# A change to a kernel

A Trainium2 kernel in Tile for eight cores. Each change is traced through the code before it is run; then its result is given, and at the end why.

## The inputs

From the reference program:

~~~python
kernel_name = 'mk_adj_preln_d4_adj_r2_e48ccd'
~~~

The reference program's inputs, by name, type and shape, before any split over the cores:

~~~text
x: bfloat16 [4096, 128]
adj: bfloat16 [4096, 4096]
L0_gnn_W_in: bfloat16 [128, 128]
L0_gnn_W_out: bfloat16 [128, 128]
L2_gnn_weight: bfloat16 [256, 128]
L3_gnn_W: bfloat16 [128, 128]
L3_gnn_b: bfloat16 [128]
~~~

## The kernel

This version passes the check below.

~~~python
from concourse import mybir
from concourse.masks import make_identity
BF = mybir.dt.bfloat16
F32 = mybir.dt.float32
ALU = mybir.AluOpType
ACT = mybir.ActivationFunctionType
CORES = ("core_a", "core_b", "hbm")
G = [list(range(8))]
EPS = 1e-5
def input_shard_spec():
    return {"x": (CORES, None), "adj": (CORES, None)}
def kernel(tc, ins, outs):
    nc = tc.nc
    x, adj, out = ins["x"], ins["adj"], outs[0]
    from contextlib import ExitStack
    with ExitStack() as ctx:
        sb = ctx.enter_context(tc.sbuf_pool(name="sb", bufs=1))
        wk = ctx.enter_context(tc.sbuf_pool(name="wk", bufs=3))
        ps = ctx.enter_context(tc.psum_pool(name="ps", bufs=1))
        A0 = [sb.tile([128, 512], BF, name=f"A0_{b}") for b in range(4)]
        A = [None] + [sb.tile([128, 4, 512], BF, name=f"A{s}") for s in range(1, 8)]
        AT = [sb.tile([128, 2, 512], BF, name=f"AT{j}") for j in range(16)]
        xs = sb.tile([128, 4, 128], BF, name="xs")
        wio = sb.tile([128, 256], BF, name="wio")
        wa = sb.tile([128, 128], BF, name="wa")
        wb = sb.tile([128, 128], BF, name="wb")
        w3 = sb.tile([128, 128], BF, name="w3")
        b3 = sb.tile([128, 128], BF, name="b3")
        ones = sb.tile([128, 128], BF, name="ones")
        ftp = [sb.tile([128, 2, 128], BF, name=f"ftp{h}") for h in range(2)]
        ident = sb.tile([128, 128], BF, name="ident")
        ctx.enter_context(tc.manual_schedule(engines={mybir.EngineType.PE, mybir.EngineType.DVE, mybir.EngineType.Activation, mybir.EngineType.SP, mybir.EngineType.Pool}))
        nc.scalar.preload_act_table(ACT.Sqrt)
        make_identity(nc, ident[:])
        nc.sync.dma_start(out=xs[:], in_=x.rearrange("(p b) f -> p b f", b=4))
        av = adj.rearrange("(p b) j -> p b j", b=4)
        for b in range(4):
            nc.sync.dma_start(out=A0[b][:], in_=av[:, b, 0:512])
            if b == 1:
                nc.sync.dma_start(out=wio[:, 0:128], in_=ins["L0_gnn_W_in"][:, :])
                nc.sync.dma_start(out=wio[:, 128:256], in_=ins["L0_gnn_W_out"][:, :])
        for s in range(1, 8):
            nc.sync.dma_start(out=A[s][:], in_=av[:, :, s * 512:(s + 1) * 512])
        nc.sync.dma_start(out=wa[:], in_=ins["L2_gnn_weight"][0:128, :])
        nc.sync.dma_start(out=wb[:], in_=ins["L2_gnn_weight"][128:256, :])
        nc.sync.dma_start(out=w3[:], in_=ins["L3_gnn_W"][:, :])
        nc.gpsimd.memset(b3[:], 0.0)
        nc.sync.dma_start(out=b3[0:1, :], in_=ins["L3_gnn_b"][None, :])
        nc.gpsimd.memset(ones[:], 1.0)
        for h in range(2):
            nc.gpsimd.memset(ftp[h][:], 0.0)
        warm = sb.tile([128, 512], BF, name="warm")
        nc.vector.memset(warm[:], 0.0)
        def bank(tag, bufs, shape=(128, 512), dt=F32):
            return ps.tile(list(shape), dt, name=tag, tag=tag, bufs=bufs)
        def keep_warm(n, cols=512):
            dump = bank("misc", 2)
            for _ in range(n):
                nc.tensor.matmul(dump[:, 0:cols], warm[:, 0:128], warm[:, 0:cols], start=True, stop=True)
        keep_warm(5)
        gall = sb.tile([128, 8, 516], BF, name="gall")
        rs0 = [sb.tile([128, 8, 258], BF, name=f"rs0_{h}") for h in range(2)]
        rs1 = [sb.tile([128, 8, 128], BF, name=f"rs1_{c}") for c in range(4)]
        h2a = [sb.tile([128, 8, 128], BF, name=f"h2a_{c}") for c in range(4)]
        h3a = [sb.tile([128, 8, 128], BF, name=f"h3a_{c}") for c in range(4)]
        x1a = [sb.tile([128, 8, 128], BF, name=f"x1a_{c}") for c in range(4)]
        fin = [sb.tile([128, 8, 256], BF, name=f"fin_{c}") for c in range(5)]
        bufs = [gall, *rs0, *rs1, *h2a, *h3a, *x1a, *fin]
        nsem = len(bufs)
        gi = sb.tile([128, 4, 129], BF, name="gi")
        go = sb.tile([128, 4, 129], BF, name="go")
        snd0 = [sb.tile([128, 8, 2, 129], BF, name=f"snd0_{h}") for h in range(2)]
        snd1 = [sb.tile([128, 8, 128], BF, name=f"snd1_{c}") for c in range(4)]
        h1 = [sb.tile([128, 128], BF, name=f"h1_{b}") for b in range(4)]
        h2 = [sb.tile([128, 128], BF, name=f"h2_{c}") for c in range(4)]
        h2T = [sb.tile([128, 128], BF, name=f"h2T_{c}") for c in range(4)]
        h3 = [sb.tile([128, 128], BF, name=f"h3_{c}") for c in range(4)]
        x1s = [sb.tile([128, 128], BF, name=f"x1s_{c}") for c in range(4)]
        xo = [sb.tile([128, 2, 128], BF, name=f"xo_{c}") for c in range(5)]
        xp = [sb.tile([128, 128], F32, name=f"xp_{b}") for b in range(4)]
        x1 = [sb.tile([128, 128], F32, name=f"x1_{b}") for b in range(4)]
        x2 = [sb.tile([128, 128], F32, name=f"x2_{b}") for b in range(4)]
        x3p = [sb.tile([128, 2, 128], F32, name=f"x3_{h}") for h in range(2)]
        x3 = [x3p[b // 2][:, b % 2, :] for b in range(4)]
        eps = sb.tile([128, 1], F32, name="eps")
        nc.vector.memset(eps[:], EPS)
        def layernorm_relu(dst, src):
            st = wk.tile([128, 6], F32, name="st", bufs=4)
            mv = wk.tile([128, 2], F32, name="mv", bufs=4)
            rstd = wk.tile([128, 1], F32, name="rstd", bufs=4)
            r = wk.tile([128, 128], F32, name="r", bufs=4)
            def variance():
                nc.vector.bn_aggr(mv[:], st[:])
                nc.scalar.activation(rstd[:], mv[:, 1:2], ACT.Sqrt, bias=eps[:])
            return [lambda: nc.vector.bn_stats(st[:], src),
                    variance,
                    lambda: nc.vector.tensor_scalar(r[:], src, mv[:, 0:1], 0.0, ALU.subtract, ALU.max),
                    lambda: nc.vector.reciprocal(rstd[:], rstd[:]),
                    lambda: nc.vector.tensor_scalar(dst, r[:], rstd[:], None, ALU.mult)]
        def weave(first, second=(), lag=0):
            first, second = list(first), list(second)
            for i in range(max(len(first), lag + len(second))):
                if i < len(first):
                    first[i]()
                if 0 <= i - lag < len(second):
                    second[i - lag]()
        h0 = sb.tile([128, 4, 128], BF, name="h0")
        h0T = sb.tile([128, 4, 128], BF, name="h0T")
        nc.vector.memset(gi[:, :, 128:129], 1.0)
        nc.vector.memset(go[:, :, 128:129], 1.0)
        st0 = wk.tile([128, 4, 6], F32, name="st0", bufs=1)
        mv0 = wk.tile([128, 4, 2], F32, name="mv0", bufs=1)
        rs = wk.tile([128, 4], F32, name="rs", bufs=1)
        nm = wk.tile([128, 2], F32, name="nm", bufs=1)
        r0 = wk.tile([128, 2, 128], F32, name="r0", bufs=1)
        for b in range(4):
            nc.vector.bn_stats(st0[:, b, :], xs[:, b, :])
        for b in range(4):
            nc.vector.bn_aggr(mv0[:, b, :], st0[:, b, :])
        nc.scalar.activation(rs[:], mv0[:, :, 1:2].rearrange("p b o -> p (b o)"), ACT.Sqrt, bias=eps[:])
        for b in range(2):
            nc.vector.tensor_scalar(r0[:, b, :], xs[:, b, :], mv0[:, b, 0:1], 0.0, ALU.subtract, ALU.max)
        nc.vector.reciprocal(rs[:], rs[:])
        nc.vector.scalar_tensor_tensor(nm[:], mv0[:, 2:4, 0:1].rearrange("p b o -> p (b o)"), -1.0, rs[:, 2:4], ALU.mult, ALU.mult)
        for b in range(2):
            nc.vector.tensor_scalar(h0[:, b, :], r0[:, b, :], rs[:, b:b + 1], None, ALU.mult)
        for b in range(2, 4):
            nc.scalar.activation(h0[:, b, :], xs[:, b, :], ACT.Relu, bias=nm[:, b - 2:b - 1], scale=rs[:, b:b + 1])
        def tile_of(s, bq, b):
            return A[s][:, b, bq:512:4] if s else A0[b][:, bq:512:4]
        def project(h):
            pt = bank("misc", 2, (128, 256), BF)
            for k in range(2):
                nc.tensor.transpose(pt[:, k * 128:(k + 1) * 128], h0[:, 2 * h + k, :], ident[:])
            nc.vector.tensor_copy(h0T[:, 2 * h:2 * h + 2, :], pt[:].rearrange("p (b f) -> p b f", b=2))
        def project2(h):
            pg = bank("med", 2)
            for k in range(2):
                nc.tensor.matmul(pg[:, k * 256:(k + 1) * 256], h0T[:, 2 * h + k, :], wio[:], start=True, stop=True)
            v = pg[:].rearrange("p (k w f) -> p k w f", k=2, w=2)
            nc.vector.tensor_copy(go[:, 2 * h:2 * h + 2, 0:128], v[:, :, 1, :])
            nc.scalar.copy(gi[:, 2 * h:2 * h + 2, 0:128], v[:, :, 0, :])
        with tc.collective(replica_groups=G, shared_outs=[t[:] for t in bufs], sems=nsem) as cc:
            sem = dict(zip([id(t) for t in bufs], cc.sems))
            def bcast(dst, src, part=slice(0, 128), **how):
                inc = cc.remote_dma_broadcast_einops(dst[part, :, :], src, remote_sem=sem[id(dst)], **how)
                cc.wait_inc(sem[id(dst)], inc, acquire=[dst[:]])
            AG = dict(repeat="R p f -> S p R f")
            A2A = dict(rearrange="R p S f -> S p R f")
            def partials(s, hb):
                pc = bank("med", 2, (128, 2, 129))
                for bb in range(2):
                    for b in range(4):
                        nc.tensor.matmul(pc[:, bb, :], tile_of(s, 2 * hb + bb, b), go[:, b, :], start=b == 0, stop=b == 3)
                if s == 7 and hb == 1:
                    nc.scalar.copy(snd0[hb][:, s, :, :], pc[:])
                else:
                    nc.vector.tensor_copy(snd0[hb][:, s, :, :], pc[:])
            def transposes(s, hb, eng):
                tp = bank("big", 4, (128, 2, 512), BF)
                for bb in range(2):
                    for b in range(4):
                        nc.tensor.transpose(tp[:, bb, b * 128:(b + 1) * 128], tile_of(s, 2 * hb + bb, b), ident[:])
                if eng == "v":
                    nc.vector.tensor_copy(AT[2 * s + hb][:], tp[:])
                else:
                    nc.scalar.copy(AT[2 * s + hb][:], tp[:])
            tp0 = [bank("big", 4, (128, 2, 512), BF) for _ in range(2)]
            for b in range(4):
                for bq in range(4):
                    nc.tensor.transpose(tp0[bq // 2][:, bq % 2, b * 128:(b + 1) * 128], tile_of(0, bq, b), ident[:])
            project(0)
            project(1)
            project2(0)
            project2(1)
            for hb in range(2):
                nc.scalar.copy(AT[hb][:], tp0[hb][:])
            transposes(1, 0, "s")
            transposes(1, 1, "s")
            bcast(gall, gi[:].rearrange("p b f -> p (b f)"), **AG)
            for s in range(8):
                if s > 5:
                    transposes(2, s - 6, "s")
                for hb in range(2):
                    partials(s, hb)
            for hb in range(2):
                bcast(rs0[hb], snd0[hb][:].rearrange("p s b f -> p s (b f)"), **A2A)
            def at(j, lo, hi):
                return AT[j // 2][:, j % 2, lo:hi]
            rsum = sb.tile([128, 4, 129], F32, name="rsum")
            d0 = sb.tile([128, 4], F32, name="d0")
            inv0 = sb.tile([128, 4], F32, name="inv0")
            inv1 = sb.tile([128, 4], F32, name="inv1")
            z = sb.tile([128, 4], F32, name="z")
            def l0_sum(h):
                t4 = wk.tile([128, 4, 258], BF, name="t4", bufs=2)
                t2 = wk.tile([128, 2, 258], BF, name="t2", bufs=2)
                nc.vector.tensor_add(t4[:], rs0[h][:, 0:4, :], rs0[h][:, 4:8, :])
                nc.vector.tensor_add(t2[:], t4[:, 0:2, :], t4[:, 2:4, :])
                nc.vector.tensor_add(rsum[:, 2 * h:2 * h + 2, :].rearrange("p b f -> p (b f)"), t2[:, 0, :], t2[:, 1, :])
            def l1_degrees():
                degc = rsum[:, :, 128:129].rearrange("p b o -> p (b o)")
                nc.gpsimd.tensor_scalar(z[:], degc, 0.0, None, ALU.is_equal)
                nc.gpsimd.tensor_add(inv1[:], degc, z[:])
                nc.vector.reciprocal(inv1[:], inv1[:])
                nc.gpsimd.tensor_scalar(z[:], z[:], -1.0, 1.0, ALU.mult, ALU.add)
                nc.gpsimd.tensor_mul(inv1[:], inv1[:], z[:])
            for i in range(10):
                transposes(3 + i // 2, i % 2, "s" if i % 2 else "v")
                if i == 6:
                    l0_sum(0)
            l0_sum(1)
            degc = rsum[:, :, 128:129].rearrange("p b o -> p (b o)")
            nc.vector.scalar_tensor_tensor(d0[:], degc, 0.0, degc, ALU.is_le, ALU.max)
            nc.vector.reciprocal(inv0[:], d0[:])
            nc.vector.scalar_tensor_tensor(xp[0][:], rsum[:, 0, 0:128], inv0[:, 0:1], xs[:, 0, :], ALU.mult, ALU.add)
            for b in range(1, 4):
                nc.gpsimd.tensor_scalar(xp[b][:], rsum[:, b, 0:128], inv0[:, b:b + 1], None, ALU.mult)
                nc.gpsimd.tensor_add(xp[b][:], xp[b][:], xs[:, b, :])
            acc = []
            rd = [wk.tile([128, 1], F32, name="rd", bufs=4) for _ in range(4)]
            rd1 = [wk.tile([128, 1], F32, name="rd1", bufs=4) for _ in range(4)]
            for b in range(4):
                acc.append(bank("big", 4, (128, 129)) if b < 2 else bank("med", 2, (128, 129)))
                for j in range(32):
                    nc.tensor.matmul(acc[b][:], at(j, b * 128, (b + 1) * 128), gall[:, j // 4, (j % 4) * 129:(j % 4 + 1) * 129],
                                     start=j == 0, stop=j == 31)
            def row_degree(b):
                deg = acc[b][:, 128:129]
                return [lambda: nc.vector.tensor_scalar(rd1[b][:], deg, 0.0, None, ALU.is_le),
                        lambda: nc.vector.scalar_tensor_tensor(rd[b][:], deg, 1.0, rd1[b][:], ALU.mult, ALU.max),
                        lambda: nc.vector.reciprocal(rd[b][:], rd[b][:])]
            for f in row_degree(0):
                f()
            for b in range(4):
                nc.vector.scalar_tensor_tensor(x1[b][:], acc[b][:, 0:128], rd[b][:], xp[b][:], ALU.mult, ALU.add)
                weave(layernorm_relu(h1[b][:], x1[b][:]), row_degree(b + 1) if b < 3 else (), 1)
            l1_degrees()
            def l1_mm(pbs, c, b):
                for s in range(8):
                    nc.tensor.matmul(pbs[s // 4][:, s % 4 * 128:(s % 4 + 1) * 128], tile_of(s, c, b), h1[b][:],
                                     start=b == 0 and s % 4 == 0, stop=b == 3, skip_group_check=True)
            def l1_send(pbs, c):
                for hs in range(2):
                    dst = snd1[c][:, hs * 4:hs * 4 + 4, :]
                    src = pbs[hs][:].rearrange("p (s f) -> p s f", s=4)
                    if hs == 0 and c != 2:
                        nc.vector.tensor_copy(dst, src)
                    else:
                        nc.scalar.copy(dst, src)
                bcast(rs1[c], snd1[c][:], **A2A)
            def l1_sum(c):
                sm = bank("misc", 2, (128, 128))
                for r in range(8):
                    nc.tensor.matmul(sm[:], ident[:], rs1[c][:, r, :], start=r == 0, stop=r == 7)
                return [lambda: nc.vector.scalar_tensor_tensor(x2[c][:], sm[:], inv1[:, c:c + 1], x1[c][:], ALU.mult, ALU.add),
                        *layernorm_relu(h2[c][:], x2[c][:]),
                        lambda: bcast(h2a[c], h2[c][:], **AG)]
            def l1_sum_vector(c):
                u4 = wk.tile([128, 4, 128], BF, name="u4", bufs=1)
                u2 = wk.tile([128, 2, 128], BF, name="u2", bufs=1)
                u1 = wk.tile([128, 128], F32, name="u1", bufs=1)
                return [lambda: nc.vector.tensor_add(u4[:], rs1[c][:, 0:4, :], rs1[c][:, 4:8, :]),
                        lambda: nc.vector.tensor_add(u2[:], u4[:, 0:2, :], u4[:, 2:4, :]),
                        lambda: nc.vector.tensor_add(u1[:], u2[:, 0, :], u2[:, 1, :]),
                        lambda: nc.vector.scalar_tensor_tensor(x2[c][:], u1[:], inv1[:, c:c + 1], x1[c][:], ALU.mult, ALU.add),
                        *layernorm_relu(h2[c][:], x2[c][:]),
                        lambda: bcast(h2a[c], h2[c][:], **AG)]
            def l2_own(c):
                tr = bank("med", 2, (128, 128), BF)
                nc.tensor.transpose(tr[:], h2[c][:], ident[:])
                nc.scalar.copy(h2T[c][:], tr[:])
            ROWS = [(128, slice(0, 128), slice(b, b + 1)) for b in range(4)]
            class Pass:
                def __init__(self, src, pieces, evac):
                    self.pieces = pieces
                    self.F = [bank("big", 4, (128, bs.stop - bs.start, w)) for w, _, bs in pieces]
                    self.done = [0] * len(pieces)
                    self.src = src
                    self.evac = evac
                    self.ft = [None] * len(pieces)
                def run(self, i, *cs):
                    w, rows, bs = self.pieces[i]
                    for c in cs:
                        for r in range(8):
                            j = 4 * r + c
                            rhs = AT[j // 2][:, j % 2, :].rearrange("q (b p) -> q b p", b=4)[:, bs, rows]
                            nc.tensor.matmul(self.F[i][:], self.src[c][:, r, :], rhs,
                                             start=self.done[i] == 0, stop=self.done[i] == 31)
                            self.done[i] += 1
                    if self.done[i] == 32 and w < 128:
                        self.ft[i] = ftp[bs.start // 2]
                        nc.vector.tensor_copy(self.ft[i][:, :, rows], self.F[i][:])
                    elif self.done[i] == 32:
                        self.ft[i] = wk.tile([128, bs.stop - bs.start, w], BF, name=f"ft{w}_{bs.stop - bs.start}", bufs=4)
                        if self.evac == "s":
                            nc.scalar.copy(self.ft[i][:], self.F[i][:])
                        elif self.evac == "g":
                            nc.gpsimd.tensor_copy(self.ft[i][:], self.F[i][:])
                        else:
                            nc.vector.tensor_copy(self.ft[i][:], self.F[i][:])
            pbs = {c: [bank("big", 4) for _ in range(2)] for c in range(2)}
            for b in range(3):
                for c in range(2):
                    l1_mm(pbs[c], c, b)
            for c in range(2):
                l1_mm(pbs[c], c, 3)
                l1_send(pbs[c], c)
            pb2 = [bank("big", 4) for _ in range(2)]
            for b in range(4):
                l1_mm(pb2, 2, b)
            l1_send(pb2, 2)
            weave(l1_sum_vector(0))
            pb3 = [bank("big", 4) for _ in range(2)]
            for b in range(2):
                l1_mm(pb3, 3, b)
            sum1 = l1_sum(1)
            for b in range(2, 4):
                l1_mm(pb3, 3, b)
            l1_send(pb3, 3)
            sum2 = l1_sum(2)
            weave(sum1, sum2, 3)
            l2 = Pass(h2a, ROWS, "s")
            l2_pn = {}
            def l2_mm(b):
                l2_pn[b] = bank("med", 2, (128, 128))
                nc.tensor.matmul(l2_pn[b][:], h2T[b][:], wa[:], start=True, stop=False)
                nc.tensor.matmul(l2_pn[b][:], l2.ft[b][:, 0, :], wb[:], start=False, stop=True)
            def l2_post(b):
                return [lambda: nc.vector.tensor_add(x3[b], l2_pn[b][:], x2[b][:]),
                        *layernorm_relu(h3[b][:], x3[b]),
                        lambda: bcast(h3a[b], h3[b][:], **AG)]
            l2.run(0, 0)
            l2.run(1, 0)
            weave(l1_sum(3))
            l2.run(2, 0)
            l2_own(0)
            l2.run(3, 0)
            l2.run(0, 1)
            l2_own(1)
            l2.run(1, 1)
            l2.run(2, 1)
            l2_own(2)
            l2.run(3, 1)
            l2.run(0, 2)
            l2_own(3)
            l2.run(0, 3)
            l2.run(1, 2)
            l2_mm(0)
            l2.run(1, 3)
            l2.run(2, 2)
            l2_mm(1)
            weave(l2_post(0), l2_post(1), 4)
            l2.run(2, 3)
            l2.run(3, 2)
            l2.run(3, 3)
            l2_mm(2)
            l3 = Pass(h3a, ROWS, "v")
            l3.run(0, 0)
            l2_mm(3)
            weave(l2_post(2), l2_post(3), 4)
            nc.scalar.preload_act_table(ACT.Silu)
            def l3_mm(pn, ft):
                nc.tensor.matmul(pn, ones[:], b3[:], start=True, stop=False)
                nc.tensor.matmul(pn, ft, w3[:], start=False, stop=True)
            def l3a_out(b):
                pn = bank("med", 2, (128, 128))
                l3_mm(pn[:], l3.ft[b][:, 0, :])
                nc.scalar.activation(x1s[b][:], pn[:], ACT.Silu)
                bcast(x1a[b], x1s[b][:], **AG)
            l3.run(1, 0)
            l3.run(0, 1)
            l3.run(1, 1)
            l3.run(2, 0, 1)
            l3.run(0, 2)
            l3.run(1, 2)
            l3.run(0, 3)
            l3.run(1, 3)
            l3a_out(0)
            l3.run(2, 2)
            l3a_out(1)
            l3.run(2, 3)
            l3.run(3, 0)
            l3a_out(2)
            l3.run(3, 1, 2, 3)
            cuts = [(0, 0, 64), (0, 64, 128), (2, 0, 64), (2, 64, 96), (2, 96, 128)]
            l4 = Pass(x1a, [(hi - lo, slice(lo, hi), slice(b, b + 2)) for b, lo, hi in cuts], "v")
            l4.run(0, 0)
            l3a_out(3)
            def l3b_out(i):
                w, rows, bs = l4.pieces[i]
                pn = bank("med", 2, (128, 2, 128))
                sl = wk.tile([128, 2, 128], F32, name="sl")
                for k in range(2):
                    l3_mm(pn[:, k, :], l4.ft[i][:, k, :])
                nc.scalar.activation(sl[rows, :, :], pn[rows, :, :], ACT.Silu)
                nc.vector.tensor_add(xo[i][rows, :, :], sl[rows, :, :], x3p[bs.start // 2][rows, :, :])
                bcast(fin[i], xo[i][rows, :, :].rearrange("p k f -> p (k f)"), part=rows, **AG)
            def store(i):
                w, rows, bs = l4.pieces[i]
                nc.sync.dma_start(out=out.rearrange("(r p b) f -> p r b f", r=8, b=4)[rows, :, bs, :],
                                  in_=fin[i][rows, :, :].rearrange("p r (b f) -> p r b f", b=2))
            l4.run(1, 0)
            for c in range(1, 3):
                for i in range(2):
                    l4.run(i, c)
            l4.run(0, 3)
            l4.run(1, 3)
            l4.run(2, 0)
            l3b_out(0)
            store(0)
            l4.run(2, 1)
            l3b_out(1)
            store(1)
            l4.run(2, 2, 3)
            l4.run(3, 0)
            l4.run(3, 1)
            l3b_out(2)
            l4.run(3, 2, 3)
            l4.run(4, 0)
            l4.run(4, 1)
            l3b_out(3)
            store(3)
            store(2)
            l4.run(4, 2, 3)
            l3b_out(4)
            store(4)
~~~

## The check

Each version is built for the chip and then run in the instruction-level simulator with its race detector on. The run must end, and the outputs must be finite and agree with the reference within bounds. A version can fail by a data race, a semaphore race, a deadlock, NaN or inf, wrong values, a read of memory that it has not written, or a refusal by the build. The simulator fills memory that was never written with NaN and refuses most reads of bytes that still belong to an earlier tile. Tile gives a tile its slot at its first write; tiles of one tag take their slots in the order in which the code first writes them, while other ready work may be reordered; a deadlock over slots is found when the kernel is built.

## Change 1, to the kernel above

~~~diff
--- before.py
+++ after.py
@@ -19,7 +19,9 @@
         ps = ctx.enter_context(tc.psum_pool(name="ps", bufs=1))
         A0 = [sb.tile([128, 512], BF, name=f"A0_{b}") for b in range(4)]
         A = [None] + [sb.tile([128, 4, 512], BF, name=f"A{s}") for s in range(1, 8)]
-        AT = [sb.tile([128, 2, 512], BF, name=f"AT{j}") for j in range(16)]
+        AT = [sb.tile([128, 2, 512], BF, name=f"AT{j}") for j in range(14)]
+        S7 = sb.tile([128, 16, 128], BF, name="S7")
+        AT7 = sb.tile([128, 2, 512, 2], BF, name="AT7")
         xs = sb.tile([128, 4, 128], BF, name="xs")
         wio = sb.tile([128, 256], BF, name="wio")
         wa = sb.tile([128, 128], BF, name="wa")
@@ -41,6 +43,7 @@
                 nc.sync.dma_start(out=wio[:, 128:256], in_=ins["L0_gnn_W_out"][:, :])
         for s in range(1, 8):
             nc.sync.dma_start(out=A[s][:], in_=av[:, :, s * 512:(s + 1) * 512])
+        nc.sync.dma_start(out=S7[:], in_=adj.rearrange("(a g) (s k r) -> s k a g r", g=16, s=8, k=4)[7])
         nc.sync.dma_start(out=wa[:], in_=ins["L2_gnn_weight"][0:128, :])
         nc.sync.dma_start(out=wb[:], in_=ins["L2_gnn_weight"][128:256, :])
         nc.sync.dma_start(out=w3[:], in_=ins["L3_gnn_W"][:, :])
@@ -185,8 +188,12 @@
                     partials(s, hb)
             for hb in range(2):
                 bcast(rs0[hb], snd0[hb][:].rearrange("p s b f -> p s (b f)"), **A2A)
-            def at(j, lo, hi):
-                return AT[j // 2][:, j % 2, lo:hi]
+            def at(j):
+                return AT[j // 2][:, j % 2, :] if j < 28 else AT7[:, j // 2 - 14, :, j % 2]
+            def transposes7(h):
+                i = S7[:].rearrange("p g r -> p (g r)").bitcast(F32).rearrange("p (g c h) -> p h g c", g=16, h=2)[:, h]
+                o = AT7[:, h].rearrange("p n w -> p (n w)").bitcast(F32).rearrange("p (b a k) -> p k b a", b=4, k=4)
+                nc.vector.transpose(o, i)
             rsum = sb.tile([128, 4, 129], F32, name="rsum")
             d0 = sb.tile([128, 4], F32, name="d0")
             inv0 = sb.tile([128, 4], F32, name="inv0")
@@ -195,9 +202,9 @@
             def l0_sum(h):
                 t4 = wk.tile([128, 4, 258], BF, name="t4", bufs=2)
                 t2 = wk.tile([128, 2, 258], BF, name="t2", bufs=2)
-                nc.vector.tensor_add(t4[:], rs0[h][:, 0:4, :], rs0[h][:, 4:8, :])
-                nc.vector.tensor_add(t2[:], t4[:, 0:2, :], t4[:, 2:4, :])
-                nc.vector.tensor_add(rsum[:, 2 * h:2 * h + 2, :].rearrange("p b f -> p (b f)"), t2[:, 0, :], t2[:, 1, :])
+                return [lambda: nc.vector.tensor_add(t4[:], rs0[h][:, 0:4, :], rs0[h][:, 4:8, :]),
+                        lambda: nc.vector.tensor_add(t2[:], t4[:, 0:2, :], t4[:, 2:4, :]),
+                        lambda: nc.vector.tensor_add(rsum[:, 2 * h:2 * h + 2, :].rearrange("p b f -> p (b f)"), t2[:, 0, :], t2[:, 1, :])]
             def l1_degrees():
                 degc = rsum[:, :, 128:129].rearrange("p b o -> p (b o)")
                 nc.gpsimd.tensor_scalar(z[:], degc, 0.0, None, ALU.is_equal)
@@ -205,16 +212,15 @@
                 nc.vector.reciprocal(inv1[:], inv1[:])
                 nc.gpsimd.tensor_scalar(z[:], z[:], -1.0, 1.0, ALU.mult, ALU.add)
                 nc.gpsimd.tensor_mul(inv1[:], inv1[:], z[:])
-            for i in range(10):
+            for i in range(8):
                 transposes(3 + i // 2, i % 2, "s" if i % 2 else "v")
-                if i == 6:
-                    l0_sum(0)
-            l0_sum(1)
-            degc = rsum[:, :, 128:129].rearrange("p b o -> p (b o)")
-            nc.vector.scalar_tensor_tensor(d0[:], degc, 0.0, degc, ALU.is_le, ALU.max)
-            nc.vector.reciprocal(inv0[:], d0[:])
-            nc.vector.scalar_tensor_tensor(xp[0][:], rsum[:, 0, 0:128], inv0[:, 0:1], xs[:, 0, :], ALU.mult, ALU.add)
-            for b in range(1, 4):
+                if i in (2, 4):
+                    transposes7(i // 2 - 1)
+            def l0_degrees(h):
+                degc = rsum[:, 2 * h:2 * h + 2, 128:129].rearrange("p b o -> p (b o)")
+                return [lambda: nc.vector.scalar_tensor_tensor(d0[:, 2 * h:2 * h + 2], degc, 0.0, degc, ALU.is_le, ALU.max),
+                        lambda: nc.vector.reciprocal(inv0[:, 2 * h:2 * h + 2], d0[:, 2 * h:2 * h + 2])]
+            def l0_x(b):
                 nc.gpsimd.tensor_scalar(xp[b][:], rsum[:, b, 0:128], inv0[:, b:b + 1], None, ALU.mult)
                 nc.gpsimd.tensor_add(xp[b][:], xp[b][:], xs[:, b, :])
             acc = []
@@ -223,18 +229,23 @@
             for b in range(4):
                 acc.append(bank("big", 4, (128, 129)) if b < 2 else bank("med", 2, (128, 129)))
                 for j in range(32):
-                    nc.tensor.matmul(acc[b][:], at(j, b * 128, (b + 1) * 128), gall[:, j // 4, (j % 4) * 129:(j % 4 + 1) * 129],
+                    nc.tensor.matmul(acc[b][:], at(j)[:, b * 128:(b + 1) * 128], gall[:, j // 4, (j % 4) * 129:(j % 4 + 1) * 129],
                                      start=j == 0, stop=j == 31)
             def row_degree(b):
                 deg = acc[b][:, 128:129]
                 return [lambda: nc.vector.tensor_scalar(rd1[b][:], deg, 0.0, None, ALU.is_le),
                         lambda: nc.vector.scalar_tensor_tensor(rd[b][:], deg, 1.0, rd1[b][:], ALU.mult, ALU.max),
                         lambda: nc.vector.reciprocal(rd[b][:], rd[b][:])]
-            for f in row_degree(0):
-                f()
+            weave(row_degree(0))
+            weave(l0_sum(0) + l0_degrees(0))
+            nc.vector.scalar_tensor_tensor(xp[0][:], rsum[:, 0, 0:128], inv0[:, 0:1], xs[:, 0, :], ALU.mult, ALU.add)
+            l0_x(1)
             for b in range(4):
                 nc.vector.scalar_tensor_tensor(x1[b][:], acc[b][:, 0:128], rd[b][:], xp[b][:], ALU.mult, ALU.add)
-                weave(layernorm_relu(h1[b][:], x1[b][:]), row_degree(b + 1) if b < 3 else (), 1)
+                second = row_degree(b + 1) if b < 3 else []
+                if b == 0:
+                    second = l0_sum(1) + l0_degrees(1) + [lambda: l0_x(2), lambda: l0_x(3)] + second
+                weave(layernorm_relu(h1[b][:], x1[b][:]), second, 1)
             l1_degrees()
             def l1_mm(pbs, c, b):
                 for s in range(8):
@@ -284,7 +295,7 @@
                     for c in cs:
                         for r in range(8):
                             j = 4 * r + c
-                            rhs = AT[j // 2][:, j % 2, :].rearrange("q (b p) -> q b p", b=4)[:, bs, rows]
+                            rhs = at(j).rearrange("q (b p) -> q b p", b=4)[:, bs, rows]
                             nc.tensor.matmul(self.F[i][:], self.src[c][:, r, :], rhs,
                                              start=self.done[i] == 0, stop=self.done[i] == 31)
                             self.done[i] += 1
@@ -420,8 +431,8 @@
             l4.run(4, 0)
             l4.run(4, 1)
             l3b_out(3)
+            store(2)
             store(3)
-            store(2)
             l4.run(4, 2, 3)
             l3b_out(4)
             store(4)
~~~

### Trace

1. Hunks in order.
- `AT` shrinks from 16 to 14 tiles; `S7` [128,16,128] BF and `AT7` [128,2,512,2] BF are new.
- A new SP DMA fills `S7` from `adj`.
- `at` now takes only `j` and picks `AT` or `AT7`; `transposes7(h)` is a VectorE transpose on fp32 views.
- `l0_sum` returns lambdas instead of issuing.
- The transpose loop goes from 10 trips to 8, with `transposes7` after i=2 and i=4; `l0_degrees(h)` and `l0_x(b)` replace the straight-line degree code.
- The acc matmul uses `at(j)[:, ...]`, and the L0 sum work moves behind `row_degree(0)` and into the b=0 weave.
- `Pass.run` reads `at(j)`.
- `store(2)` and `store(3)` swap.

2. What does the DMA put in `S7`? The local `adj` is 512 x 4096. `"(a g) (s k r) -> s k a g r"` with g=16, s=8, k=4 gives a=32, r=128; `[7]` leaves [4,32,16,128]. The destination is [128,16,128]. Element counts are equal: 4·32·16·128 = 262144 = 128·2048. In walk order, partition p = 32k+a, so `S7[32k+a, g, r] = adj[16a+g, 3584+128k+r]`.

3. Can that DMA mis-address? The Trainium skill's DMA page warns about an SBUF side whose non-leading dim steps partitions. Here the SBUF side is `S7[:]`, with partitions in dim 0; the split k,a is on the DRAM side. The ranks differ (4 against 3), and k and a cannot merge because their strides are 128 and 65536. Whether the builder accepts unequal ranks of equal size is not settled by the printed lines, so a build refusal keeps some weight. Runs are 256 bytes, 2048 in all, far below the descriptor limit. There is no cast, since the same `adj` already goes to BF tiles on SP.

4. Input view of `transposes7`. Per partition, 2048 bf16 become 1024 fp32, split `(g c h)` with g=16, h=2, so c=32. Word (g,c,h) holds r = 4c+2h and 4c+2h+1. `[:, h]` is [128,16,32], step 2 words. For a block (k,g) the partitions are a=0..31 and the free dim is c=0..31: one 32x32 block, the size the Trainium skill gives for a VectorE transpose.

5. Output view. `AT7[:, h]` is 512 words n, each holding a w=0,1 pair. `(b a k)` with b=4, k=4 gives a=32 and n = 128b+4a+k'. The view is p k' b a, [128,4,4,32], with word strides 1, 128, 4. Blocks run in order (k',b), so block g = 4k'+b. The transpose puts input (32k+a, g, c) at output partition 32k+c, word 128b+4a+k'.

6. Does this equal the removed PE transpose? The old `AT` for j = 28+2h+w held `[q, 128b+p] = adj[4p+b, 3584+4q+2h+w]`. With p = 4a+k', 4p+b = 16a+4k'+b = 16a+g: the row matches. With q = 32k+c, 4q+2h+w = 128k+4c+2h+w: the column matches. First value: a=g=c=0, k=0, h=0 gives adj[0,3584] at `AT7[0,0,0,0]`. Last: a=31, g=15, k=3, c=31, h=1, w=1 gives adj[511,4095] at `AT7[127,1,511,1]`. A middle one, g=6: k'=1, b=2, n=256+4a+1, so p=4a+1 and row 4p+2=16a+6. All agree.

7. Reader index. `AT7[:, j // 2 - 14, :, j % 2]`: j=28 gives (0,0), 29 (0,1), 30 (1,0), 31 (1,1), which is (h,w). j=27 gives `AT[13]`, the last of 14. Rows or columns come with a 4-byte step along the free dim; bf16 at 2-byte offsets is element-aligned, and the partition step is one row. Legal for both the stationary and the moving operand.

8. Could a bf16 pair seen as fp32 be altered? A pair (1.0, 0) is word 0x00003f80, an fp32 subnormal. Input and output are both fp32, so no width conversion intervenes, and the operation moves elements. The Trainium skill lists transpose as a reshape mode ahead of the crossbar; it does not say that subnormals are flushed. A NaN pattern would need a non-finite upper half, which adjacency data does not have.

9. Are both written before use? `transposes7(0)` is issued at i=2 and `(1)` at i=4 (i//2-1 = 0, 1), both before the acc loop that reads j>=28. Each writes 512 whole words of its half, so all of `AT7` is covered. The loop of 8 covers s=3..6, tiles `AT[6]`..`AT[13]`; s=0, 1, 2 are made earlier. `A[7]` is still loaded for `partials` and `l1_mm`.

10. Is any PSUM slot wait turned into a cycle? The loop loses two "big" tiles; each remaining one is evacuated by the copy inside `transposes`. acc[0..1] take "big", acc[2..3] "med", whose partials were already copied out. The PE acc matmuls wait on `gall` and the AT copies only, all earlier in the VectorE and ScalarE streams. `l0_sum(0)` waits for `rs0` behind `row_degree(0)`, and nothing that sends `rs0` depends on that, as the sends are traced earlier. No cycle appears.

11. L0 order. `weave(l0_sum(0) + l0_degrees(0))` writes rsum blocks 0 and 1, then d0 and inv0 columns 0:2; `xp[0]` and `l0_x(1)` read only columns 0 and 1. At b=0, `second` has 3+2+2+3 = 10 entries, lag 1, 11 trips: sum(1), degrees(1), l0_x(2), l0_x(3), row_degree(1). Then x1[1] reads rd[1] and xp[1]; x1[2] and x1[3] follow xp[2] and xp[3]. `l1_degrees` comes after all of rsum. The lambdas bind h and their tiles inside each function call, so there is no late-binding slip; `row_degree(b + 1)` is evaluated at once.

12. t4 and t2 have two slots for two uses, first written 0 then 1. GpSimd in `l0_x` touches SBUF only.

13. Space grows by 8 KiB less 4 KiB. A rough sum: adjacency tiles and AT about 68 KiB, shared receive buffers about 68, sends and per-block tiles about 38, work pool about 16, weights and the rest about 6, so near 196 against about 208 KiB. More than 5 KiB remains.

14. Stores: fin[2] and fin[3] are distinct tiles, and `l3b_out(2)` and `(3)` both precede their stores. The swap alters SP order alone.

15. The riskiest new access is the VectorE fp32-view transpose from `S7` into `AT7`; the index algebra of steps 4 to 7 closes it. What remains open is builder acceptance of unequal ranks in that transpose and in the `S7` DMA. The forecast is a pass, with a build refusal as the main alternative.

Verdict before the run: it passes the check (chance of passing: 77 in 100).

### Result

The version deadlocked.

~~~text
concourse.bass_interp.DeadlockException: Deadlock detected!
Tile AT7_129 (needed by I-559, InstStreamTranspose from kernel.py::196) is waiting for a slot of tag 'AT7' (without tag= or offset=, a tile's tag is its name) of pool 'sb' (bufs=1); all of that tag's slots are held by AT7_121.
If the tiles on a line above must be live at the same time, raise bufs= for their tag or give some of them another tag.
Core 0, ins I-579, InstTensorCopy from kernel.py::168 deadlocked waiting for instruction I-559, InstStreamTranspose from kernel.py::196 to start in instruction I-579
Core 0, ins I-580, InstStreamTranspose from kernel.py::196 deadlocked waiting for instruction I-579, InstTensorCopy from kernel.py::168 to start in instruction I-580
Core 0, ins I-600, InstTensorCopy from kernel.py::168 deadlocked waiting for instruction I-580, InstStreamTranspose from kernel.py::196 to start in instruction I-600
Core 0, ins I-640, InstMatmult from kernel.py::232 deadlocked waiting for instruction I-579, InstTensorCopy from kernel.py::168 to complete in instruction I-640
Core 0, ins I-641, InstMatmult from kernel.py::232 deadlocked waiting for instruction I-579, InstTensorCopy from kernel.py::168 to complete in instruction I-641
Core 0, ins I-641, InstMatmult from kernel.py::232 deadlocked waiting for instruction I-640, InstMatmult from kernel.py::232 to start in instruction I-641
Core 0, ins I-642, InstMatmult from kernel.py::232 deadlocked waiting for instruction I-641, InstMatmult from kernel.py::232 to start in instruction I-642
Core 0, ins I-644, InstMatmult from kernel.py::232 deadlocked waiting for instruction I-643, InstMatmult
~~~

## Trying a fix

The message says that `AT7_129`, needed by the transpose I-559, waits for the one slot of tag `AT7`, held by `AT7_121`. Change 1 gives its new tile `name="AT7"`, but the list `AT` with `name=f"AT{j}"` for j below 14 already makes an `AT7`; without a tag, the name is the tag. `AT[7]` is written at i=1 (s=3, hb=1), before `transposes7(0)` at i=2, and is read until L4, behind the acc matmuls. Those need I-579, likely the VectorE copy at i=4, queued behind I-559: a cycle. The message is cut at its last line. Both tiles must be live together, so the new one needs its own tag. Renaming it suffices; `bufs=2` would pad `AT[7]` to the larger size. `S7` repeats no printed name.

~~~diff
--- before.py
+++ after.py
@@ -22,5 +22,5 @@
         AT = [sb.tile([128, 2, 512], BF, name=f"AT{j}") for j in range(14)]
         S7 = sb.tile([128, 16, 128], BF, name="S7")
-        AT7 = sb.tile([128, 2, 512, 2], BF, name="AT7")
+        AT7 = sb.tile([128, 2, 512, 2], BF, name="ATS7")
         xs = sb.tile([128, 4, 128], BF, name="xs")
         wio = sb.tile([128, 256], BF, name="wio")
~~~

With its own tag `ATS7`, I-559 gets a slot at once, and the later VectorE copies and matmuls follow. The separate slot adds 2 KiB per partition, since the shared one was already sized at 4 KiB; the total stays near 196 of 208 KiB. The message shows the transposes were built, so rank refusal is unlikely. Left are values of fp32-viewed pairs, the simulator's block order, and a fault behind the deadlock. Chance of passing: 86 in 100.

The patched version passed the check.

The patched version passed: `AT[7]` and the new tile can be live together, and the `S7` DMA and the fp32-view transposes build and give values within bounds. It was not run on a chip. The patch cures the fault for the check. It gives up no part of the change and adds no order; it costs 2 KiB per partition over the failing version. The message bears out that the copy waited for is the one at i=4: I-580, the second transpose from line 196, stands behind I-579, and the code issues `transposes7(1)` directly after that copy.

## Why change 1 failed

In a pool opened with `bufs=1`, equal names mean one slot unless a `bufs=` of the tile's own says otherwise: without tag= or offset= a tile's name is its tag, as the message states, and where `name=` is given, as here, the Python variables that hold the tiles play no part. A second tile of the tag may be written only after the last use of the first. Before the change `AT0` to `AT15` and every other name in `sb` were distinct, so each tile had its own slot.

On a chip. The build stops while the instructions are being ordered, so no program exists and nothing reaches a chip.

On a chip. The build stops while the instructions are being ordered, so no program exists and nothing reaches a chip.

The trace in hindsight. Step 9 stopped short and step 10 went wrong. Step 9 asked only whether both halves "are both written before use", taking it for granted that the write could get a slot. Step 10 said "No cycle appears" after looking, among slots, only at the "big" and "med" slots of PSUM. Its claim that the acc matmuls wait on `gall` and the AT copies only is also false: for j>=28 they wait on the two `transposes7`.

No step compared the tags of `sb`, though step 1 listed `AT7` beside the 14 tiles `AT`; step 12 counted only the slots of `t4` and `t2`, in `wk`. Expanding `f"AT{j}"` at j=7 would have shown the clash.

Step 13 counted `AT7` as wholly additional. With the shared slot sized to the larger tile, the change grows `sb` by 2 KiB; the stated 4 KiB fits the patched version.

Step 15 said that what remained open was acceptance of unequal ranks, and kept a build refusal over it as the main alternative. The slot for the transpose's output was open too. The patched version has the same DMA and transposes, and they were accepted. The index algebra of steps 4 to 7 agrees with its pass.

To carry over. When a change adds a named tile to a bufs=1 pool, expand the f-string names already in that pool and compare. Unless `tag=`, `offset=` or a `bufs=` of the tile's own says otherwise, an equal name means one slot, and a deadlock if both tiles must be live at once.
